# A change to a kernel

A Trainium2 kernel in Tile. Each change is traced through the code before it is run; then its result is given, and at the end why.

## The inputs

The reference program's inputs, by name, type and shape:

~~~text
x: float32 [4, 512, 512]
fside_BxS2xS2_0: float32 [4, 512, 512]
ctx_1024: float32 [4, 512, 256]
L0_attn_in_proj_weight: float32 [2048, 512]
L0_attn_conv1d_weight: float32 [1024, 1, 4]
L0_attn_x_proj_weight: float32 [160, 1024]
L0_attn_dt_proj_weight: float32 [1024, 128]
L0_attn_dt_proj_bias: float32 [1024]
L0_attn_A_log: float32 [1024, 16]
L0_attn_D: float32 [1024]
L0_attn_out_proj_weight: float32 [512, 1024]
L0_ffn_gate_w: float32 [16, 512]
L0_ffn_w1: float32 [16, 128, 512]
L0_ffn_w2: float32 [16, 512, 128]
L0_ffn_w3: float32 [16, 128, 512]
L0_ffn_ws_gate: float32 [512, 512]
L0_ffn_ws_up: float32 [512, 512]
L0_ffn_ws_down: float32 [512, 512]
L0_ffn_shared_gate_w: float32 [1, 512]
~~~

## The kernel

This version passes the check below. Parts that the changes do not touch are left out, as marked.

~~~python
from contextlib import ExitStack
import concourse.bass as bass
import concourse.tile as tile
from concourse import mybir
from concourse.masks import make_identity
from concourse._compat import with_exitstack
F32 = mybir.dt.float32
BF16 = mybir.dt.bfloat16
U32 = mybir.dt.uint32
AF = mybir.ActivationFunctionType
ALU = mybir.AluOpType
AX = mybir.AxisListType
PSUM = bass.MemoryType.PSUM
DRAM = bass.MemoryType.DRAM
P = 128
B = 4
L = 512
DM = 512
NT = L // P
NK = DM // P
DI = 1024
NC = DI // P
DS = 16
DTR = 128
DC = 4
CH = 32
NJ = P // CH
NQ = DI // CH
NQC = P // CH
NG = DS // NJ
NP = 2
NU = NG * NQC // NP
UNITS = [(g + i, p) for g in range(0, NG, 2) for p in range(NQC // NP) for i in range(2)]
GROUPS = [(0, 2), (2, 1), (3, 1)]
BACK_STEPS, FRONT_STEPS, LATE = 165, 110, 100
NB_U = 17
PE, ACT, POOL, SP = "PE", "Activation", "Pool", "SP"
STOP = 1e30
I2 = 256
E = 16
NE = 20
W2 = NK * 2 * P
EPS_LN = 1e-5
EPS_Q = 1e-6
QMAX = 127.0
MAGIC = 12582912.0
def name_of(x):
    return x.tensor.name if hasattr(x, "tensor") else x.name
class Bank:
    def __init__(self, pool, *names):
        self.names, self.held, self.size = [], {}, 0
        self.add(pool, *names)
    def add(self, pool, *names):
        self.names += [(pool, name) for name in names]
        self.size += len(names)
    def take(self, shape, dtype=F32):
        pool, name = self.names.pop(0)
        t = pool.tile(shape, dtype, name=name, tag=name, bufs=1)
        self.held[name_of(t)] = pool, name
        return t
    def done(self, t):
        self.names.append(self.held.pop(name_of(t)))
    def free(self):
        return len(self.names) > 0
    def staged(self, items, product, *stages, freed=1):
        gap = [nothing] * (self.size - freed)
        return staged(items, product, *gap, *stages, every=1 if gap or self.size == freed else freed)
def nothing(item):
    pass
ENGINES_OF = {}
def staged(items, *stages, every=1):
    items = list(items)
    waits = {}
    def step(j):
        for s in reversed(range(len(stages))):
            i, rest = divmod(j - s, every)
            if rest == 0 and 0 <= i < len(items) and stages[s] is not nothing:
                yield s, i
    for j in range((len(items) - 1) * every + len(stages)):
        for s, i in step(j):
            n = PACE.written_so_far()
            waits[i] = stages[s](items[i])
            ENGINES_OF[stages[s].__qualname__] = PACE.engines_since(n)
        after = list(step(j + 1))
        engines = set().union(*(ENGINES_OF.get(stages[s].__qualname__, {"DVE"}) for s, _ in after))
        yield [waits.get(i) for _, i in after] + list(engines)
class Pace:
    FIXED = {"DVE": 60, "Activation": 220, "Pool": 130, "PE": 30, "SP": 60}
    EACH = {"DVE": 1.1, "Activation": 0.92, "Pool": 2.2}
    HOP = 120
    TABLES = {"Exp": 0, "Tanh": 0, "Silu": 1, "Ln": 2}
    SLACK = {"DVE": 200, "Activation": 1500, "Pool": 300, "PE": 4000, "SP": 1000}
    BEHIND = {"DVE": 0, "Activation": 2000, "Pool": 700, "PE": 5500, "SP": 4000}
    def __init__(self, nc):
        self.nc, self.seen, self.table, self.queue = nc, 0, None, 0
        self.engine = dict.fromkeys(self.FIXED, 0)
        self.written, self.read = {}, {}
    def key(self, ap):
        t = ap.bass_ap.tensor
        return t.name, 0 if t.shape[0] == P else ap.bass_ap.offset // (P * DM)
    def take(self, ins):
# ... lines 102 to 110 left out
        keys, outs_ = [self.key(x) for x in ins_], [self.key(x) for x in outs]
        start = max([self.engine[e]] + [self.written.get(k, 0) for k in keys])
        if e != "SP":
            start = max([start] + [max(self.written.get(k, 0), self.read.get(k, 0)) for k in outs_])
        if "DMA" in kind:
            end = start + (950 if e == "Pool" else self.FIXED[e])
# ... lines 117 to 136 left out
        for k in outs_:
            self.written[k] = done
    def update(self):
        ins = self.nc.cur_bb.bb.instructions
        while self.seen < len(ins):
            self.take(ins[self.seen])
            self.seen += 1
    def ready(self, wait):
        if wait is None or isinstance(wait, str):
            return 0
        if callable(wait):
            return 0 if wait() else float("inf")
        if isinstance(wait, (list, tuple)):
            return max([self.ready(w) for w in wait] + [0])
        return self.written.get((name_of(wait), 0), 0)
    def written_so_far(self):
        return len(self.nc.cur_bb.bb.instructions)
    def engines_since(self, n):
        names = {str(x.engine).rsplit(".", 1)[-1] for x in self.nc.cur_bb.bb.instructions[n:]}
        return {e for e in names if e in self.engine}
    def clear(self, wait, late=0):
        self.update()
        now = self.engine["DVE"] + late
        on = engines_in(wait) or {"DVE"}
        return all(self.engine[e] <= now + self.BEHIND[e] for e in on) and self.ready(wait) <= now + min(
            self.SLACK[e] for e in on
        )
def engines_in(wait):
    if isinstance(wait, str):
        return {wait}
    if isinstance(wait, (list, tuple)):
        return set().union(*map(engines_in, wait))
    return set()
def following(b, c, n):
    return (b, c + n) if c + n < NC else (b + 1, c + n - NC)
class Steps:
    def __init__(self, pace, gen):
        self.pace, self.gen, self.wait, self.over, self.written = pace, gen, None, False, 0
        self.due = None
    def go(self):
        if not self.over:
            self.written += 1
            self.wait = next(self.gen, self)
            self.over = self.wait is self
            if self.over:
                self.wait = None
    def go_if_clear(self, due=0):
        if not self.over and self.pace.clear(self.wait, max(0, due - self.written) * LATE):
            self.go()
class Kernel:
    def __init__(self, ctx, tc, args):
# ... lines 188 to 191 left out
        self.const = const = ctx.enter_context(tc.tile_pool(name="const", bufs=1))
        self.dram = ctx.enter_context(tc.tile_pool(name="dram", bufs=1, space=DRAM))
        self.small = ctx.enter_context(tc.tile_pool(name="small", bufs=4))
        self.us = ctx.enter_context(tc.tile_pool(name="us", bufs=NB_U))
        global PACE
        PACE = self.pace = Pace(nc)
        self.ident = const.tile([P, P], F32, name="ident")
        make_identity(nc, self.ident)
        self.identb = const.tile([P, P], BF16, name="identb")
        nc.vector.tensor_copy(self.identb, self.ident)
        self.half = const.tile([P, 4], F32, name="half")
        nc.gpsimd.memset(self.half, 0.5)
        self.mhalf = const.tile([P, 1], F32, name="mhalf")
        nc.gpsimd.memset(self.mhalf, -0.5)
        self.sel = const.tile([P, CH], F32, name="sel")
# ... lines 207 to 209 left out
        T = B * NT
        self.idf = const.tile([P, T, 2], F32, name="idf")
        self.topw = const.tile([P, T, 2], F32, name="topw")
        self.x1 = self.dram.tile([T, P, DM], F32, name="x1")
        self.x2 = self.dram.tile([T, P, DM], F32, name="x2")
        self.x3 = self.dram.tile([T, P, DM], F32, name="x3")
        self.xn_d = [self.dram.tile([n * L, DM], F32, name=f"xn_d{i}") for i, (_, n) in enumerate(GROUPS)]
        self.gz_d = self.dram.tile([B * NC, P, L], F32, name="gz_d")
        self.rows_d = self.dram.tile([B, 2 * DS, L], F32, name="rows_d")
# ... lines 219 to 223 left out
    def ln_stats(self, x):
        nc, small = self.nc, self.small
        stats = small.tile([P, 6], F32, name="ln_stats")
        mv = small.tile([P, 2], F32, name="ln_mv", bufs=8)
        nc.vector.bn_stats(stats, x)
        nc.vector.bn_aggr(mv, stats)
        nc.vector.tensor_scalar_mul(mv[:, 0:1], mv[:, 0:1], -1.0)
        nc.vector.tensor_scalar_add(mv[:, 1:2], mv[:, 1:2], EPS_LN)
        return mv
    def ln_scale(self, mv):
        nc = self.nc
        scale = self.small.tile([P, 2], F32, name="ln_scale", bufs=8)
        nc.gpsimd.tensor_tensor(scale[:, 1:2], mv[:, 1:2], self.mhalf, ALU.pow)
        nc.gpsimd.tensor_mul(scale[:, 0:1], mv[:, 0:1], scale[:, 1:2])
        return scale
    def ln_scaled(self, out, x, scale):
        self.nc.scalar.activation(out, x, AF.Identity, bias=scale[:, 0:1], scale=scale[:, 1:2])
    def transposes(self, tp, x, n):
        for k in range(n):
            self.nc.tensor.transpose(tp[:, k, :], x[:, k * P : (k + 1) * P], self.ident)
    def swish(self, out, t, x):
        self.nc.vector.scalar_tensor_tensor(out, t, 1.0, x, ALU.add, ALU.mult)
    def layernormed(self, b, sb, bank, xnT):
        nc = self.nc
        xs, ln, tp = {}, {}, {}
        def load(t):
            xs[t] = sb.tile([P, DM], F32, name="xin", bufs=4)
            nc.sync.dma_start(xs[t], self.x[b, t * P : (t + 1) * P, :])
        def stats(t):
            ln[t] = self.ln_stats(xs[t])
            return ln[t]
        def scale(t):
            ln[t] = self.ln_scale(ln[t])
            return ln[t]
        def scaled(t):
            self.ln_scaled(xs[t], xs[t], ln[t])
            return xs[t]
        def turn(t):
            tp[t] = bank.take([P, NK, P])
            self.transposes(tp[t], xs[t], NK)
            return tp[t]
        def turned(t):
            nc.scalar.copy(xnT[:, :, t * P : (t + 1) * P], tp[t])
            bank.done(tp[t])
        for t in range(NT):
            load(t)
        yield xs[0]
        for wait in staged(range(NT), stats, scale, scaled, turn, turned):
            yield wait, lambda: bank.free() or any(name_of(x) in bank.held for x in tp.values())
    def in_proj(self, b, bank, xnT, j):
        nc = self.nc
        win = self.win_sb.pop((b, j))
        pj = bank.take([P, L])
        for k in range(NK):
            nc.tensor.matmul(pj, win[:, k, :], xnT[:, k, :], start=(k == 0), stop=(k == NK - 1))
        return pj
    def load_win(self, b, sb, j):
        self.win_sb[b, j] = win = sb.tile([P, NK, P], F32, name="win", bufs=2 if b else 4)
        self.nc.sync.dma_start(win, self.win[j])
    def x_proj_of(self, st, out, part, c):
        w = self.wx_sb[:, :, :DTR] if part == 0 else self.wx_sb[:, :, DTR:]
        self.nc.tensor.matmul(out, w[:, c, :], st["u"][c], start=(c == 0), stop=(c == NC - 1))
    def x_proj(self, st, out, part):
        for c in range(NC):
            self.x_proj_of(st, out, part, c)
    def front(self, b):
        nc, sb, st = self.nc, self.fsb, self.state[b]
        A = self.bank_a
        xnT = sb.tile([P, NK, L], F32, name="xnT", bufs=1)
        yield from self.layernormed(b, sb, A, xnT)
        self.load_win(b, sb, 0)
        self.load_win(b, sb, NC)
        yield lambda: b - 1 in self.started
        for c in range(NC):
# ... lines 298 to 304 left out
            u = self.us.tile([P, L], F32, name="u")
            st["u"].append(u)
            nc.scalar.activation(u, pj, AF.Copy, scale=cw[:, c, DC - 1 : DC])
            v = [None] + [sb.tile([P, L], F32, name=f"tap{j}", tag="xin", bufs=4) for j in range(1, DC)]
# ... lines 309 to 321 left out
            gz = sb.tile([P, L], F32, name="gz", tag="xin", bufs=4)
# ... lines 323 to 339 left out
        dt = self.sb.tile([P, L], F32, name="dt", bufs=1)
# ... lines 341 to 347 left out
        rows = sb.tile([2 * DS, L], F32, name="rows", bufs=1)
# ... lines 349 to 351 left out
        nc.sync.dma_start(self.rows_d[b], rows)
        self.done.add(("rows", b)); print("FRONT",b,getattr(self,"slot",None), self.fronts.written if b else 0)
    def first_front(self, sb, bank):
        nc, st = self.nc, self.state[0]
# ... lines 356 to 365 left out
        def product(c):
            pj[c] = self.in_proj(0, bank, xnT, c)
            self.load_win(0, sb, c + 4)
        def conv(c):
            cw = self.convw_sb
            u = self.us.tile([P, L], F32, name="u")
            nc.scalar.activation(u, pj[c], AF.Copy, scale=cw[:, c, DC - 1 : DC])
            for j in range(1, DC):
                nc.vector.scalar_tensor_tensor(
                    u[:, j:], pj[c][:, : L - j], cw[:, c, DC - 1 - j : DC - j], u[:, j:], ALU.mult, ALU.add
                )
            bank.done(pj[c])
            st["u"].append(u)
        def silu(c):
            nc.scalar.activation(st["u"][c], st["u"][c], AF.Silu, scale=2.0)
        def sums(c):
            self.x_proj_of(st, pdt, 0, c)
            self.x_proj_of(st, pbc[: 2 * DS], 1, c)
        for _ in staged(range(NC), product, conv, silu, nothing, sums):
            pass
        st["dt"] = self.sb.tile([P, L], F32, name="dt", bufs=1)
        nc.scalar.copy(st["dt"], pdt)
        bank.done(pdt)
        rows = sb.tile([2 * DS, L], F32, name="rows", bufs=1)
# ... lines 390 to 395 left out
    def first_gates(self, sb):
        nc = self.nc
        G = self.bank_g
        pz = {}
        def product(c):
            pz[c] = self.in_proj(0, G, self.xnT0, NC + c)
            return pz[c]
        def gate(c):
            if c + 4 < NC:
                self.load_win(0, sb, NC + c + 4)
            pz[c, "g"] = sb.tile([P, L], F32, name="gz0", bufs=3)
            nc.scalar.activation(pz[c, "g"], pz[c], AF.Tanh, scale=0.5)
            return pz[c, "g"]
        def gated(c):
            self.swish(pz[c, "g"], pz[c, "g"], pz[c])
            G.done(pz[c])
            return pz[c, "g"]
        def store(c):
            nc.sync.dma_start(self.gz_d[c], pz[c, "g"])
            self.done.add(("gate", 0, c))
        yield from G.staged(range(NC), product, gate, gated, store, freed=2)
        self.first.close()
    def scan_bc(self, b, g):
        assert ("rows", b) in self.done
        for s in range(2):
            t = self.sb.tile([P, L], F32, name=f"bc{s}{g}", bufs=1)
            src = self.rows_d[b, s * DS : (s + 1) * DS, :].rearrange("(j g) l -> g j l", j=NJ)[g]
            self.nc.sync.dma_start(t, src.unsqueeze(0).to_broadcast([CH, NJ, L]))
            self.state[b]["bc"][s, g] = t
    def delta(self, b, c):
        nc, sb, st = self.nc, self.sb, self.state[b]
        Z = self.bank_a
# ... lines 428 to 433 left out
        e = sb.tile([P, L], F32, name="sp_e", bufs=1)
        w = sb.tile([P, L], F32, name="sp_w", bufs=1)
        r = sb.tile([P, L], F32, name="sp_r", bufs=1)
        dd = sb.tile([P, 2, L], F32, name="dd", bufs=2)
# ... lines 438 to 460 left out
    def spread(self, b, c, p):
        st = self.state[b]
        rep = self.sb.tile([P, NP, 2, L], F32, name="rep", bufs=3)
        for i in range(NP):
            q = p * NP + i
            self.nc.sync.dma_start(
                rep[:, i], st["dd", c][q * CH : (q + 1) * CH].unsqueeze(1).to_broadcast([CH, NJ, 2, L])
            )
        st["rep"][c, p] = rep
    def unit_inputs(self, b, c, n):
        nc, st = self.nc, self.state[b]
        g, p = UNITS[n]
        rep = st["rep"][c, p]
        da = self.pscan.tile([P, NP, L], F32, name="da", bufs=2)
        for i in range(NP):
            q = c * NQC + p * NP + i
            nc.scalar.activation(da[:, i, :], rep[:, i, 0, :], AF.Exp, scale=self.a_sb[:, q, g : g + 1])
        bu = self.sb.tile([P, NP, L], F32, name="bu", bufs=2)
        nc.gpsimd.tensor_mul(bu, st["bc"][0, g].unsqueeze(1).to_broadcast([P, NP, L]), rep[:, :, 1, :])
        st["da"][c, n], st["bu"][c, n] = da, bu
    def unit_scan(self, b, c, n):
        st = self.state[b]
        daf = st["da"][c, n].rearrange("p j l -> p (j l)")
        buf = st["bu"].pop((c, n)).rearrange("p j l -> p (j l)")
        self.nc.vector.tensor_tensor_scan(daf, daf, buf, 0.0, ALU.mult, ALU.add)
    def unit_out(self, b, c, n):
        st = self.state[b]
        g, p = UNITS[n]
        h = self.sb.tile([P, NP, L], F32, name="h", bufs=5)
        self.nc.vector.tensor_mul(h, st["da"].pop((c, n)), st["bc"][1, g].unsqueeze(1).to_broadcast([P, NP, L]))
        st["h"][c, g, p] = h
    def state_sums(self, b, c, g0):
        nc, st = self.nc, self.state[b]
        if g0 == 0:
            st["py"] = self.pscan.tile([P, L], F32, name="py", bufs=1)
            nc.tensor.matmul(st["py"], self.skips.pop((b, c)), st["u"][c], start=True, stop=False)
        py = st["py"]
# ... lines 498 to 506 left out
    def skip(self, b, c):
        if b < B:
            self.skips[b, c] = t = self.sb.tile([P, P], F32, name="skip", bufs=2)
            self.nc.sync.dma_start(t, self.skipw[c])
    def gate(self, b, c):
        st = self.state[b]
        assert ("gate", b, c) in self.done
        st["gz"] = self.sb.tile([P, L], F32, name="gzl", bufs=1)
        self.nc.sync.dma_start(st["gz"], self.gz_d[b * NC + c])
    def gated(self, b, c):
        st = self.state[b]
        self.nc.vector.scalar_tensor_tensor(st["u"][c], st["py"], 0.5, st["gz"], ALU.mult, ALU.mult)
    def back(self, b, G):
        nc, tc, st = self.nc, self.tc, self.state[b]
        with ExitStack() as outer:
            keep = outer.enter_context(tc.tile_pool(name=f"keep{b}", bufs=1, reuse_waits="tile", side="right"))
            xn = keep.tile([P, NT, DM], F32, name="xn")
            with tc.tile_pool(name=f"out{b}", bufs=2, reuse_waits="tile", side="right") as sb:
                wout = sb.tile([P, NC, DM], F32, name="wout", bufs=1)
# ... lines 526 to 530 left out
                def load(t):
                    xr[t] = sb.tile([P, DM], F32, name="xr", bufs=4)
                    nc.sync.dma_start(xr[t], self.x[b, t * P : (t + 1) * P, :])
                def product(t):
                    po[t] = G.take([P, DM])
                    for c in range(NC):
                        nc.tensor.matmul(
                            po[t], st["u"][c][:, t * P : (t + 1) * P], wout[:, c, :], start=(c == 0), stop=(c == NC - 1)
                        )
                    return po[t]
                def added(t):
                    nc.vector.tensor_add(xr[t], xr[t], po[t])
                    G.done(po[t])
                    ln[t] = self.ln_stats(xr[t])
                    return ln[t]
                def scale(t):
                    nc.sync.dma_start(self.x1[b * NT + t], xr[t])
                    ln[t] = self.ln_scale(ln[t])
                    return ln[t]
                def scaled(t):
                    self.ln_scaled(xn[:, t, :], xr[t], ln[t])
                for t in range(NT):
                    load(t)
                    yield
                yield PE, wout, lambda: ("scan", b) in self.done
                yield from G.staged(range(NT), product, added, scale, scaled)
                self.done.add(("out_proj", b))
            with tc.tile_pool(name=f"quant{b}", bufs=2, reuse_waits="tile", side="right") as sb:
                def load(t):
                    nc.sync.dma_start(xr[:, t, :], self.x1[b * NT + t])
                    return xr
                def add(t):
                    nc.gpsimd.tensor_add(xr[:, t, :], xr[:, t, :], xn[:, t, :])
                    return xr
                def store(t):
                    nc.sync.dma_start(self.x2[b * NT + t], xr[:, t, :])
                yield from self.quant_linear(sb, G, xn, self.fsideT[b], DM)
                yield ACT, xn, self.no_table
                self.table = True
# ... lines 570 to 572 left out
                for t in range(NT):
                    nc.gpsimd.tensor_mul(xn[:, t, :I2], xn[:, t, :I2], xn[:, t, I2:])
                    if t % 2:
                        yield xn, POOL
                yield from self.quant_linear(sb, G, xn, self.ctxwT[b], I2)
                xr = sb.tile([P, NT, DM], F32, name="xr2", tag="w", bufs=1)
                yield from staged(range(NT), load, add, store)
        yield from self.moe_front(b, G)
    def quant_linear(self, sb, G, x, wT, width):
        nc, small = self.nc, self.small
        nk = width // P
        amw = small.tile([P, NK], F32, name="amw")[:, :nk]
        amx = small.tile([P, NK], F32, name="amx")[:, :nk]
        w = sb.tile([P, NK, DM], F32, name="w", bufs=1)[:, :nk, :]
        for k in range(nk):
            nc.sync.dma_start(w[:, k, :], wT[k * P : (k + 1) * P, :])
        xT = sb.tile([P, NK, L], F32, name="xT", bufs=1)[:, :nk, :]
        tp = {}
        def turn(k):
            tp[k] = G.take([P, NT, P])
            for t in range(NT):
                nc.tensor.transpose(tp[k][:, t, :], x[:, t, k * P : (k + 1) * P], self.ident)
            return tp[k]
        def largest(k):
            flat = tp[k].rearrange("p t q -> p (t q)")
            nc.vector.tensor_reduce(amx[:, k : k + 1], flat, AX.X, ALU.max, apply_absolute_value=True)
            nc.scalar.copy(xT[:, k, :], flat)
            G.done(tp[k])
            return w
        def largest_w(k):
            nc.vector.tensor_reduce(amw[:, k : k + 1], w[:, k, :], AX.X, ALU.max, apply_absolute_value=True)
        yield PE, x
        yield from G.staged(range(nk), turn, largest, largest_w)
        s = small.tile([P, NK], F32, name="s")[:, :nk]
        rs = small.tile([P, NK], F32, name="rs")[:, :nk]
# ... lines 608 to 617 left out
        ds = sb.tile([P, NK, P], F32, name="ds", bufs=1)
# ... lines 619 to 621 left out
        wsc = small.tile([P, 4], F32, name="wsc")
        rwsc = small.tile([P, 4], F32, name="rwsc")
        xsc = small.tile([P, NT], F32, name="xsc")
        rxsc = small.tile([P, NT], F32, name="rxsc")
        ps = {}
        def scale(sc, rsc):
            nc.vector.tensor_scalar(sc, sc, EPS_Q, 1.0 / QMAX, ALU.max, ALU.mult)
            nc.vector.reciprocal(rsc, sc)
        def scaled(src, d):
            ps = G.take([P, nk, P])
            for k in range(nk):
                nc.tensor.matmul(ps[:, k, :], src[k], d[:, k, :], start=True, stop=True)
            return ps
        def flat(ps):
            return ps.rearrange("p k q -> p (k q)")
        def w_rows(o):
            ps[o] = scaled([w[:, k, o * P : (o + 1) * P] for k in range(nk)], ds)
            return ps[o]
        def w_largest(o):
            nc.vector.tensor_reduce(wsc[:, o : o + 1], flat(ps[o]), AX.X, ALU.max, apply_absolute_value=True)
            G.done(ps[o])
        yield from G.staged(range(4), w_rows, w_largest)
        scale(wsc, rwsc)
        yield ACT, rwsc
        drs = sb.tile([P, NK, P], F32, name="drs", tag="ds", bufs=1)
        for k in range(nk):
            nc.scalar.activation(drs[:, k, :], self.ident, AF.Copy, scale=rs[:, k : k + 1])
        def row_of(cols):
            pr = G.take([P, 4, P])
            for j in range(4):
                nc.tensor.matmul(
                    pr[:, j, :], cols[:, j : j + 1].to_broadcast([P, P]), self.ident, start=True, stop=True
                )
            return pr
        def kept(pr, name):
            out = sb.tile([P, DM], F32, name=name, bufs=1)
            nc.scalar.copy(out, pr.rearrange("p j q -> p (j q)"))
            G.done(pr)
            return out
# ... lines 661 to 667 left out
        wqT = sb.tile([P, NK, DM], BF16, name="wqT", bufs=1)[:, :nk, :]
        xqT = sb.tile([P, NK, L], BF16, name="xqT", bufs=1)[:, :nk, :]
        xq = {}
        def w_scaled(k):
            nc.vector.scalar_tensor_tensor(
                w[:, k, :], w[:, k, :], s[:, k : k + 1], rwsc_row, ALU.mult, ALU.mult
            )
            return w
        def w_magic(k):
            nc.scalar.activation(w[:, k, :], w[:, k, :], AF.Copy, bias=MAGIC)
        def w_integer(k):
            nc.scalar.activation(wqT[:, k, :], w[:, k, :], AF.Copy, bias=-MAGIC)
        def x_rows(t):
            ps[t] = scaled([xT[:, k, t * P : (t + 1) * P] for k in range(nk)], drs)
            return ps[t]
        def x_largest(t):
            one = slice(t, t + 1)
            nc.vector.tensor_reduce(xsc[:, one], flat(ps[t]), AX.X, ALU.max, apply_absolute_value=True)
            scale(xsc[:, one], rxsc[:, one])
            return rxsc
        def x_magic(t):
            nc.scalar.activation(
                x[:, t, DM - width :], flat(ps[t]), AF.Copy, bias=MAGIC, scale=rxsc[:, t : t + 1]
            )
            G.done(ps[t])
        def x_integer(t):
            xq[t] = sb.tile([P, DM], BF16, name="xq")[:, :width]
            nc.scalar.activation(xq[t], x[:, t, DM - width :], AF.Copy, bias=-MAGIC)
            return xq[t]
        def x_turned(t):
            ps[t] = G.take([P, nk, P], BF16)
            for k in range(nk):
                nc.tensor.transpose(ps[t][:, k, :], xq[t][:, k * P : (k + 1) * P], self.identb)
            return ps[t]
        def x_kept(t):
            nc.scalar.copy(xqT[:, :, t * P : (t + 1) * P], ps[t])
            G.done(ps[t])
        yield from G.staged(range(NT), x_rows, x_largest, x_magic, freed=2)
        rounded = staged(range(nk), w_scaled, w_magic, w_integer)
        for wait in G.staged(range(NT), lambda t: None, x_integer, x_turned, x_kept):
            yield wait, next(rounded, None)
        for wait in rounded:
            yield wait
        def product(t):
            ps[t] = G.take([P, DM])
            for k in range(nk):
                nc.tensor.matmul(
                    ps[t], xqT[:, k, t * P : (t + 1) * P], wqT[:, k, :], start=(k == 0), stop=(k == nk - 1)
                )
            return ps[t]
        def out(t):
            nc.vector.scalar_tensor_tensor(x[:, t, :], ps[t], xsc[:, t : t + 1], wsc_row, ALU.mult, ALU.mult)
            G.done(ps[t])
        yield PE, wqT, xqT
        yield from G.staged(range(NT), product, out)
    def moe_front(self, b, G):
        nc, tc = self.nc, self.tc
        group = max(i for i, (first, _) in enumerate(GROUPS) if first <= b)
        first = GROUPS[group][0]
        with tc.tile_pool(name=f"moe{b}", bufs=2, reuse_waits="tile", side="right") as sb:
            gate = sb.tile([P, NK, E + 1], F32, name="gate", bufs=1)
            nc.sync.dma_start(gate, self.gatew)
            xnT = sb.tile([P, NK, L], F32, name="xnT3", bufs=1)
            w2 = sb.tile([P, NE - E, DM], F32, name="ws2", bufs=1)
            ws, xr, ln, ps = {}, {}, {}, {}
            def load(t):
                xr[t] = sb.tile([P, DM], F32, name="xr3", bufs=4)
                nc.sync.dma_start(xr[t], self.x2[b * NT + t])
            def stats(t):
                ln[t] = self.ln_stats(xr[t])
                return ln[t]
            def scale(t):
                ln[t] = self.ln_scale(ln[t])
                return ln[t]
            def scaled(t):
                self.ln_scaled(xr[t], xr[t], ln[t])
                return xr[t]
            def turn(t):
                r = (b - first) * L + t * P
                nc.sync.dma_start(self.xn_d[group][r : r + P, :], xr[t])
                ps[t] = G.take([P, NK, P])
                self.transposes(ps[t], xr[t], NK)
                return ps[t]
            def turned(t):
                nc.scalar.copy(xnT[:, :, t * P : (t + 1) * P], ps[t])
                G.done(ps[t])
            def weights(e):
                if e < NE - E:
                    ws[e] = sb.tile([P, W2], F32, name="ws13")
                    nc.sync.dma_start(ws[e], self.wexp[(E + e) * P : (E + e + 1) * P, :W2])
            for t in range(NT):
                load(t)
            yield xr[0]
            yield from staged(range(NT), stats, scale, scaled, turn, turned)
            weights(0)
            weights(1)
            for e in range(NE - E):
                nc.sync.dma_start(w2[:, e, :], self.wexp[(E + e) * P : (E + e + 1) * P, W2:])
            sg = yield from self.route(sb, G, b, xnT, gate)
            hs = {}
            def up(e):
                ps[e] = G.take([P, L])
                for k in range(NK):
                    o = (2 * k + 1) * P
                    nc.tensor.matmul(ps[e], ws[e][:, o : o + P], xnT[:, k, :], start=(k == 0), stop=(k == NK - 1))
                weights(e + 2)
                return ps[e]
            def gate_of(e):
                ps[e, "g"] = G.take([P, L])
                for k in range(NK):
                    o = 2 * k * P
                    nc.tensor.matmul(
                        ps[e, "g"], ws[e][:, o : o + P], xnT[:, k, :], start=(k == 0), stop=(k == NK - 1)
                    )
                return ps[e, "g"]
            def silu(e):
                hs[e] = sb.tile([P, L], F32, name="hsh", bufs=4)
                nc.scalar.activation(hs[e], ps[e, "g"], AF.Tanh, scale=0.5)
                return hs[e]
            def swish(e):
                self.swish(hs[e], hs[e], ps[e, "g"])
                G.done(ps[e, "g"])
            def times(e):
                nc.vector.scalar_tensor_tensor(hs[e], hs[e], 0.5, ps[e], ALU.mult, ALU.mult)
                G.done(ps[e])
                return hs[e]
            yield from staged(range(NE - E), gate_of, silu, swish, up, times, every=2)
            def down(t):
                ps[t] = G.take([P, DM])
                for e, h in hs.items():
                    nc.tensor.matmul(
                        ps[t], h[:, t * P : (t + 1) * P], w2[:, e, :], start=(e == 0), stop=(e == NE - E - 1)
                    )
                return ps[t], xr[t]
            def add(t):
                nc.vector.scalar_tensor_tensor(xr[t], ps[t], sg[:, t : t + 1], xr[t], ALU.mult, ALU.add)
                G.done(ps[t])
                return xr[t]
            def store(t):
                nc.sync.dma_start(self.x3[b * NT + t], xr[t])
            for t in range(NT):
                load(t)
            yield PE, list(hs.values())
            yield from G.staged(range(NT), down, add, store)
        self.done.add(("moe", b))
    def route(self, sb, G, b, xnT, gate):
# ... lines 814 to 825 left out
        lg = sb.tile([P, NT, E + 1], F32, name="lg")
        nc.vector.tensor_copy(lg, pl[:, :, : E + 1])
        G.done(pl)
        m = sb.tile([P, NT], F32, name="rt_m")
        nc.vector.tensor_reduce(m, lg[:, :, :E], AX.X, ALU.max, negate=True)
        p = sb.tile([P, NT, E + 1], F32, name="rt_p")
# ... lines 832 to 836 left out
        sg = sb.tile([P, NT], F32, name="sg")
# ... lines 838 to 842 left out
        top = sb.tile([P, NT, 8], F32, name="rt_top")
        idx = sb.tile([P, NT, 8], U32, name="rt_idx")
        for t in range(NT):
            nc.vector.max(top[:, t, :], p[:, t, :E])
            nc.vector.max_index(idx[:, t, :], top[:, t, :], p[:, t, :E])
            if t % 2:
                yield
        nc.vector.tensor_copy(self.idf[:, b * NT : (b + 1) * NT, :], idx[:, :, 0:2])
        nc.vector.tensor_add(m, top[:, :, 0], top[:, :, 1])
        nc.vector.reciprocal(m, m)
        nc.vector.tensor_mul(
            self.topw[:, b * NT : (b + 1) * NT, :], top[:, :, 0:2], m.unsqueeze(2).to_broadcast([P, NT, 2])
        )
        self.done.add(("route", b))
        return sg
    def experts(self, sb, group, bank, ahead):
        nc = self.nc
        first, n = GROUPS[group]
        T, t0 = n * NT, first * NT
        NS = 2 * T + E - 1
        yield lambda: ("route", first + n - 1) in self.done
        pos = sb.tile([P, T, 2], U32, name=f"pos{group}", bufs=1)
        tok = sb.tile([P, NS], U32, name=f"tok{group}", bufs=1)
        wrow = sb.tile([P, NS], U32, name=f"wrow{group}", bufs=1)
        yield from self.sort(sb, bank, t0, T, pos, tok, wrow)
        y_d = self.dram.tile([NS * P, DM], F32, name=f"y_d{group}")
        yield from self.expert_tiles(sb, bank, ahead, NS, tok, wrow, self.xn_d[group], y_d)
        yield lambda: ("moe", first + n - 1) in self.done
        xr, ys = {}, {}
        def load(t):
            xr[t] = sb.tile([P, DM], F32, name="xr4", tag="xs")
            nc.sync.dma_start(xr[t], self.x3[t0 + t])
            ys[t] = sb.tile([P, 2, DM], F32, name="yg", tag="wx")
            for i in range(2):
                nc.gpsimd.indirect_dma_start(
                    out=ys[t][:, i, :],
                    out_offset=None,
                    in_=y_d,
                    in_offset=bass.IndirectOffsetOnAxis(ap=pos[:, t, i : i + 1], axis=0),
                )
            return ys[t], xr[t]
        def add(t):
            for i in range(2):
                nc.vector.scalar_tensor_tensor(
                    xr[t], ys[t][:, i, :], self.topw[:, t0 + t, i : i + 1], xr[t], ALU.mult, ALU.add
                )
            return xr[t]
        def store(t):
            b, r = divmod(t0 + t, NT)
            nc.sync.dma_start(self.out[b, r * P : (r + 1) * P, :], xr[t])
        yield from staged(range(T), load, add, store)
    def sort(self, sb, G, t0, T, pos, tok, wrow):
        nc = self.nc
        NS = 2 * T + E - 1
        def iota(name, pattern, base, mult):
            n = 1
            for _, size in pattern:
                n *= size
            t = sb.tile([P, n], F32, name=name, bufs=1)
            nc.gpsimd.iota(
                t, pattern=pattern, base=base, channel_multiplier=mult, allow_small_or_imprecise_dtypes=True
            )
            return t
        iota_e = iota("iota_e", [[1, E]], 0, 0)
        iota_p = iota("iota_p", [[1, P]], 0, 0)
        iota_s = iota("iota_s", [[1, NS]], 0, 0)
        tokf = iota("tokf", [[P, T]], 0, 1)
        lane = iota("lane", [[0, 1]], 0, 1)
        lower = sb.tile([P, P], F32, name="lower", bufs=1)
        nc.gpsimd.memset(lower, 1.0)
        nc.gpsimd.affine_select(lower, lower, [[1, P]], ALU.is_gt, 0.0, base=0, channel_multiplier=-1)
        ones = sb.tile([P, P], F32, name="ones", bufs=1)
        nc.gpsimd.memset(ones, 1.0)
        keep = sb.tile([P, E, T], F32, name="keep", bufs=1)
        nc.gpsimd.memset(keep, 1.0)
        nc.gpsimd.memset(keep[:, :, 0:1], 0.0)
        mk = [sb.tile([P, T, E], F32, name=f"mk{i}", bufs=1) for i in range(2)]
        for i in range(2):
            nc.vector.tensor_tensor(
                mk[i],
                iota_e.unsqueeze(1).to_broadcast([P, T, E]),
                self.idf[:, t0 : t0 + T, i : i + 1].to_broadcast([P, T, E]),
                ALU.is_equal,
            )
        both = sb.tile([P, T, E], F32, name="both", bufs=1)
        nc.vector.tensor_add(both, mk[0], mk[1])
        yield both, G.free
        flat = both.rearrange("p t e -> p (t e)")
        pr = G.take([P, 2, T, E])
        nc.tensor.matmul(pr[:, 0].rearrange("p t e -> p (t e)"), lower, flat, start=True, stop=True)
        nc.tensor.matmul(pr[:, 1].rearrange("p t e -> p (t e)"), ones, flat, start=True, stop=True)
        yield pr
        early = sb.tile([P, T, E], F32, name="early", bufs=1)
        nc.vector.tensor_copy(early, pr[:, 0])
        tot = sb.tile([P, E, T], F32, name="tot", tag="both", bufs=1)
        nc.vector.tensor_copy(tot, pr[:, 1].rearrange("p t e -> p e t"))
        G.done(pr)
        run = sb.tile([P, E, T], F32, name="run", bufs=1)
        nc.vector.tensor_tensor_scan(
# ... lines 942 to 949 left out
        n = sb.tile([P, E], F32, name="n_tiles", bufs=1)
        nc.vector.tensor_scalar(n, run[:, :, T - 1], (P - 1) / 2.0, 1.0 / P, ALU.add, ALU.mult)
        nc.vector.tensor_scalar(n, n, MAGIC, -MAGIC, ALU.add, ALU.add)
        end = sb.tile([P, E], F32, name="end", bufs=1)
        nc.vector.tensor_tensor_scan(end, ones[:, :E], n, 0.0, ALU.mult, ALU.add)
        first = sb.tile([P, E], F32, name="first", bufs=1)
        nc.vector.tensor_sub(first, end, n)
        nc.vector.tensor_scalar_mul(first, first, float(P))
        past = sb.tile([P, NS, E], F32, name="past", tag="wx")
# ... lines 959 to 964 left out
        ex = sb.tile([P, NS], F32, name="ex", bufs=1)
# ... lines 966 to 973 left out
        posf = sb.tile([P, T, 2], F32, name="posf", bufs=1)
# ... lines 975 to 978 left out
        sl = sb.tile([P, T, 2], F32, name="sl", bufs=1)
        nc.vector.tensor_scalar(sl, posf, -(P - 1) / 2.0, 1.0 / P, ALU.add, ALU.mult)
        nc.vector.tensor_scalar(sl, sl, MAGIC, -MAGIC, ALU.add, ALU.add)
        rm = sb.tile([P, T, 2], F32, name="rm", bufs=1)
# ... lines 983 to 985 left out
        for t in range(T):
            for i in range(2):
                at_r = sb.tile([P, P], F32, name="at_r", bufs=2)
                nc.vector.tensor_scalar(at_r, iota_p, rm[:, t, i : i + 1], None, ALU.is_equal)
                at_s = sb.tile([P, NS], F32, name="at_s", bufs=2)
# ... lines 991 to 999 left out
    def expert_tiles(self, sb, bank, ahead, NS, tok, wrow, xn_d, y_d):
        nc = self.nc
        xs, ws = {}, {}
        few = min(ahead, 3)
        def load(s):
            xs[s] = sb.tile([P, DM], F32, name="xs")
# ... lines 1006 to 1011 left out
            ws[s] = sb.tile([P, W2 + DM], F32, name="wx")
# ... lines 1013 to 1018 left out
        def steps(s):
# ... lines 1020 to 1023 left out
            xT = sb.tile([P, NK, P], F32, name="xT", bufs=few)
# ... lines 1025 to 1034 left out
            h = sb.tile([P, P], F32, name="hs", bufs=few)
# ... lines 1036 to 1044 left out
            y = sb.tile([P, DM], F32, name="ys", bufs=few)
# ... lines 1046 to 1051 left out
        while ended < NS:
            while loaded < NS and loaded - ended < ahead:
                load(loaded)
                loaded += 1
            while started < loaded and len(going) < bank.size:
                going.append(Steps(self.pace, steps(started)))
                started += 1
            self.pace.update()
            one = min(going, key=lambda g: self.pace.ready(g.wait))
            yield one.wait
            one.go()
# ... lines 1063 to 1065 left out
    def run(self, ctx):
        nc, tc = self.nc, self.tc
        self.ps = ctx.enter_context(tc.tile_pool(name="ps", bufs=1, space=PSUM, side="right"))
        self.bank_a = Bank(self.ps, "bank_a")
        self.bank_g = Bank(self.ps, "bank_b", "bank_g")
        scan = ExitStack()
        self.pscan = scan.enter_context(tc.tile_pool(name="pscan", bufs=1, space=PSUM))
        w = scan.enter_context(tc.tile_pool(name="w1", bufs=1))
        self.sb = scan.enter_context(tc.tile_pool(name="sb1", bufs=2))
        self.convw_sb = w.tile([P, NC, DC], F32, name="convw_sb")
        nc.sync.dma_start(self.convw_sb, self.convw)
        nc.vector.tensor_scalar_mul(self.convw_sb, self.convw_sb, 0.5)
        self.bdt_sb = w.tile([P, NC], F32, name="bdt_sb")
        nc.sync.dma_start(self.bdt_sb, self.bdt)
        self.a_sb = w.tile([P, NQ, NG], F32, name="a_sb")
        nc.sync.dma_start(self.a_sb, self.alog)
        nc.scalar.activation(self.a_sb, self.a_sb, AF.Exp)
        nc.vector.tensor_scalar(self.a_sb, self.a_sb, -1.0, -1e-27, ALU.mult, ALU.min)
        self.wx_sb = w.tile([P, NC, DTR + 2 * DS], F32, name="wx_sb")
        self.wdt_sb = w.tile([P, DI], F32, name="wdt_sb")
        self.win_sb = {}
        with tc.tile_pool(name="front", bufs=2) as fsb:
            self.fsb = fsb
            self.first = ExitStack()
            sb = self.first.enter_context(tc.tile_pool(name="first", bufs=1))
            self.xnT0 = sb.tile([P, NK, L], F32, name="xnT0", bufs=1)
            bank = Bank(self.ps, "bank_a", "bank_b", "bank_g")
            bank.add(self.pscan, "py")
            self.first_front(sb, bank)
            self.deltas, self.copies = {}, []
            for c in range(2):
                self.steps_of(0, c)
                self.skip(0, c)
            self.end(self.deltas[0, 0])
            for p in range(NQC // NP):
                self.spread(0, 0, p)
            self.copies.append((0, 1, 0))
            self.fronts = Steps(self.pace, (w for b in range(1, B) for w in self.front(b)))
            self.unit_inputs(0, 0, 0)
            pool = ctx.enter_context(ExitStack())
            routed = self.rts = Steps(self.pace, self.first_experts())
            backs = self.bks = Steps(self.pace, self.backs(pool))
            backs.due = lambda slot: BACK_STEPS * max(0, slot / (NC * NU) - 1)
            routed.due = lambda slot: 308 * max(0, slot / (NC * NU) - 3)
            self.fronts.due = lambda slot: FRONT_STEPS * slot / (NC * NU)
            self.scan_batch(0, [Steps(self.pace, self.first_gates(sb))])
            for b in range(1, B - 1):
                self.scan_batch(b, [backs])
            assert self.fronts.over
        self.done.add("fronts")
        self.scan_batch(B - 1, [backs, routed])
        self.finish(B - 1, 0)
        self.finish(B - 1, 1)
        print("SCAN END routed", routed.written)
        scan.close()
        ps = ctx.enter_context(tc.tile_pool(name="ps2", bufs=1, space=PSUM, reuse_waits="tile"))
        self.bank_g.add(ps, "bank_0")
        self.bank_a.add(ps, "bank_1")
        bank = Bank(ps, "bank_2", "bank_3", "bank_4")
        last = ctx.enter_context(tc.tile_pool(name="last", bufs=8, reuse_waits="tile"))
        steps = [backs, routed, Steps(self.pace, self.experts(last, 2, bank, 8))]
        while steps:
            self.table = False
            self.pace.update()
            one = min(steps, key=lambda x: self.pace.ready(x.wait))
            assert self.pace.ready(one.wait) < float("inf")
            one.go()
            if one.over:
                steps.remove(one)
        self.in_order()
    def backs(self, stack):
        for b in range(B):
            if b == B - 2:
                yield lambda: "fronts" in self.done
                self.esb = stack.enter_context(self.tc.tile_pool(name="experts", bufs=2, side="right"))
                self.done.add("pool")
            yield from self.back(b, self.bank_g); print("BACK",b,getattr(self,"slot",None),self.bks.written)
    def first_experts(self):
        yield lambda: "pool" in self.done
        for group in range(2):
            print("ROUTED", self.slot, self.rts.written)
            yield from self.experts(self.esb, group, self.bank_a, 2)
            print("ROUTED", self.slot, self.rts.written)
    def no_table(self):
        return not self.table
    def end(self, steps):
        while not steps.over:
            self.table = False
            steps.go()
    def in_order(self):
        last = {}
        info = mybir.DependencyInfo(mybir.DependencyClass.NoSync, mybir.DependencyReason.DATA)
        for ins in list(self.nc.cur_bb.bb.instructions):
            if type(ins).__name__.startswith("BassTile"):
                continue
            prev = last.get(ins.engine)
            if prev is not None:
                self.tc.add_manual_dep(ins, prev.name, info, reason="order")
            last[ins.engine] = ins
    def finish(self, b, n):
        if n == 0:
            self.state_sums(b, NC - 1, NG // 2)
        elif n == 1:
            self.gated(b, NC - 1)
            self.done.add(("scan", b))
    def scan_batch(self, b, beside):
        self.started.add(b)
        for i in range(NC * NU):
            c, n = divmod(i, NU)
            self.table = False
            self.slot = b * NC * NU + i
            nb, nc = following(b, c, (n + 1) // NU)
            if nb < B:
                self.unit_inputs(nb, nc, (n + 1) % NU)
            if n == 4:
                self.state_sums(b, c, 0)
            if n == 0 and c:
                self.state_sums(b, c - 1, NG // 2)
            if b and not c:
                self.finish(b - 1, n)
            self.more(beside)
            self.unit_scan(b, c, n)
            if n == 1 and c:
                self.gated(b, c - 1)
            self.more(beside)
            self.unit_out(b, c, n)
            if n == 2:
                self.gate(b, c)
                self.steps_of(*following(b, c, 2))
            if n == 5:
                self.skip(*following(b, c, 2))
# ... lines 1197 to 1199 left out
            while self.copies:
                db, dc, p = self.copies[0]
                if db < B:
                    late = (db, dc) == following(b, c, 1) and n == NU - 2 + p or (db, dc) == (b, c)
                    if late:
                        self.end(self.deltas[db, dc])
                    elif not self.deltas[db, dc].over or self.pace.ready(self.state[db]["dd", dc]) > self.pace.engine["DVE"]:
                        break
                    self.spread(db, dc, p)
# ... lines 1209 to 1213 left out
    def steps_of(self, b, c):
        if b < B:
            self.deltas[b, c] = Steps(self.pace, self.delta(b, c))
    def more(self, beside):
        for x in [*self.deltas.values(), self.fronts, *beside, self.fronts, *beside]:
            x.go_if_clear(x.due(self.slot) if x.due else 0)
@with_exitstack
def decoder_layer(ctx: ExitStack, tc: tile.TileContext, args):
    Kernel(ctx, tc, args).run(ctx)
# ... lines 1223 to 1248 left out
def kernel(**inputs):
    import numpy as np
    import concourse.bacc as bacc
    from concourse.bass_utils import run_bass_kernel_spmd
    ins = _laid_out({name: np.asarray(a) for name, a in inputs.items()})
    nc = bacc.Bacc("TRN2", target_bir_lowering=False, num_devices=1)
    args = {
        name: nc.dram_tensor(f"in_{name}", a.shape, mybir.dt.from_np(a.dtype), kind="ExternalInput").ap()
        for name, a in ins.items()
    }
    args["out"] = nc.dram_tensor("out_0", (B, L, DM), F32, kind="ExternalOutput").ap()
# ... lines 1260 to 1264 left out
~~~

## The check

Each version is built for the chip and then run in the instruction-level simulator with its race detector on. The run must end, and the outputs must be finite and agree with the reference within bounds. A version can fail by a data race, a semaphore race, a deadlock, NaN or inf, wrong values, a read of memory that it has not written, or a refusal by the build. The simulator fills memory that was never written with NaN and refuses most reads of bytes that still belong to an earlier tile. Tile gives a tile its slot at its first write; tiles of one tag take their slots in the order in which the code first writes them, while other ready work may be reordered; a deadlock over slots is found when the kernel is built.

## Change 1, to the kernel above

~~~diff
--- before.py
+++ after.py
@@ -31,7 +31,7 @@
 NP = 2
 NU = NG * NQC // NP
 UNITS = [(g + i, p) for g in range(0, NG, 2) for p in range(NQC // NP) for i in range(2)]
-GROUPS = [(0, 2), (2, 1), (3, 1)]
+GROUPS = [(0, 2), (2, 2)]
 BACK_STEPS, FRONT_STEPS, LATE = 165, 110, 100
 NB_U = 17
 PE, ACT, POOL, SP = "PE", "Activation", "Pool", "SP"
@@ -890,7 +890,7 @@
         def store(t):
             b, r = divmod(t0 + t, NT)
             nc.sync.dma_start(self.out[b, r * P : (r + 1) * P, :], xr[t])
-        yield from staged(range(T), load, add, store)
+        yield from staged(range(T), load, *[nothing] * (ahead - 2), add, store)
     def sort(self, sb, G, t0, T, pos, tok, wrow):
         nc = self.nc
         NS = 2 * T + E - 1
@@ -1123,7 +1123,7 @@
         self.bank_a.add(ps, "bank_1")
         bank = Bank(ps, "bank_2", "bank_3", "bank_4")
         last = ctx.enter_context(tc.tile_pool(name="last", bufs=8, reuse_waits="tile"))
-        steps = [backs, routed, Steps(self.pace, self.experts(last, 2, bank, 8))]
+        steps = [backs, routed, Steps(self.pace, self.experts(last, 1, bank, 8))]
         while steps:
             self.table = False
             self.pace.update()
@@ -1142,10 +1142,7 @@
             yield from self.back(b, self.bank_g); print("BACK",b,getattr(self,"slot",None),self.bks.written)
     def first_experts(self):
         yield lambda: "pool" in self.done
-        for group in range(2):
-            print("ROUTED", self.slot, self.rts.written)
-            yield from self.experts(self.esb, group, self.bank_a, 2)
-            print("ROUTED", self.slot, self.rts.written)
+        yield from self.experts(self.esb, 0, self.bank_a, 2)
     def no_table(self):
         return not self.table
     def end(self, steps):
~~~

### Trace

1. Diff, in order.
 - `GROUPS` becomes `[(0, 2), (2, 2)]`. It sizes `xn_d`, picks the group in `moe_front`, and sets `T`, `t0`, `NS` in `experts`.
 - The last `staged` of `experts` gains `ahead - 2` empty stages between `load` and `add`; tags "xs" and "wx".
 - The tail calls `experts(last, 1, bank, 8)` rather than group 2.
 - `first_experts` runs group 0 only; two prints go.

2. Do the `xn_d` rows still match? Two DRAM tiles are made, each with 2*512 = 1024 rows. In `moe_front`, b=2 and b=3 both give group 1, first 2. `r = (b - first) * L + t * P` runs 0..384 for b=2 and 512..896 for b=3, so the last write ends at row 1024. b=0,1 are as before. Every row of group 1 has a writer.

3. Group 1 in `experts`: T=8, t0=8, NS=2*8+15=31. `self.idf[:, t0 : t0 + T, ...]` covers 8..15 of the 16 columns; `topw` goes up to 15. `tokf` spans 0..1023, inside `xn_d`. `divmod(t0 + t, NT)` gives b=2 for t=0..3 and b=3 for t=4..7, so each output row of batches 2 and 3 is stored once. How `tok` and `wrow` fill padding rows is left out, but group 0 has the same T and NS, with nothing printed that depends on the group beyond `t0`.

4. Could the sort begin before routing of batch 2? It waits on `("route", first + n - 1)`, that is ("route", 3). `backs` goes through batches in sequence, so route 2 is written earlier. The combine waits on ("moe", 3), which likewise follows every `x3` store for batches 2 and 3. Tile tracks the data dependencies on those DRAM tiles. Names `pos1`, `tok1`, `wrow1`, `y_d1` occur once each.

5. PSUM: `pr` is [P,2,8,16] fp32 = 1024 bytes, within a 2 KiB bank; each of its two matmuls writes 128 columns.

6. The delayed combine, ahead=8: six empties, so `add` is stage 7 and `store` stage 8. With 8 items there are 7+9 = 16 steps.
 - Step 0: load(0). Step 6: load(6), no add yet. Step 7: add(0), then load(7); eight tiles live in eight slots.
 - Step 8: store(0), add(1); no load, since items end at 7.
 - Step 15: store(7).
 All eight "xs" and eight "wx" tiles fit without reuse among themselves. The first of them replace slots of `expert_tiles`, whose uses are written earlier.
 For ahead=2, `[nothing] * 0` leaves group 0's combine as it was: store(j-2), add(j-1), load(j) over two slots.

7. Does an empty stage upset `staged`? `stages[s] is not nothing` skips it. A step with nothing next yields an empty list, for which `ready` gives `max([] + [0])` = 0. Before add(0), `waits.get(0)` still holds load's `(ys, xr)`. `yg` is [P,2,512] = 4 KiB in a 6 KiB "wx" slot.

8. Can `in_order` close a cycle? On SP, all eight loads precede store(1); store(0) comes at step 8, after load(7). No load needs a later store, because slots suffice. Pool's gathers need only older "wx" readers.

9. Removed work: group 1's former pass in the scan. `routed` is now over sooner; `go_if_clear` checks `self.over`, and the tail's `one.go()` then removes it. It used `bank_a`, shared with `delta`; up to the end of group 0 the sequence is the old one, then it has one user fewer. The tail's assertion holds while group 1 waits for a route, since `backs` has a finite wait: `no_table` sees `self.table = False`.

10. Space in `last`, known bytes: wx 8*6144=49152, xs 16384, xT 6144, hs 1536, ys 6144, sort about 7000: some 86.4 KB. Beside it: us 34816, small and const about 2900, `experts` about 32600, keep 8192, moe about 43000. The sum is near 207900 of about 212,800 bytes. Growth over T=4 is about 1.8 KB (keep, mk0, mk1, both, early, run 256 each, plus small ones). The left-out lines of `sort` and `steps` prevent an exact total, so this remains a possible H.

11. Weighing: indices, waits, slots and banks close. The riskiest new access is the eight-deep gather into "wx", closed by `bufs=8` against T=8. Space is the one open matter, with no printed line exceeding the limit. The forecast is a pass, with a build refusal as the main alternative.

Verdict before the run: it passes the check (chance of passing: 80 in 100).

### Result

The version passed the check.

## Why change 1 passed

A near version deadlocked:

~~~text
DeadlockException: Deadlock detected!
Tile xr4_8714 (needed by I-8715, InstDMACopy from kernel.py::874) is waiting for a slot of tag 'xs' of pool 'experts' (bufs=2); all of that tag's slots are held by xr4_8668, xr4_8677.
Tile yg_8778 (needed by I-8781, InstDMACopy from kernel.py::877) is waiting for a slot of tag 'wx' of pool 'experts' (bufs=2); all of that tag's slots are held by yg_8716, yg_8758.
If the tiles on a line above must be live at the same time, raise bufs= for their tag or give some of them another tag.
  line 1257, in kernel: with tile.TileContext(nc) as tc:
~~~

From that version to this one:

~~~diff
--- before.py
+++ after.py
@@ -891,5 +891,5 @@
             b, r = divmod(t0 + t, NT)
             nc.sync.dma_start(self.out[b, r * P : (r + 1) * P, :], xr[t])
-        yield from staged(range(T), load, *[nothing] * (ahead // 2), add, store)
+        yield from staged(range(T), load, *[nothing] * (ahead - 2), add, store)
     def sort(self, sb, G, t0, T, pos, tok, wrow):
         nc = self.nc
~~~

The place most easily broken is the number of empty stages in `staged(range(T), load, *[nothing] * (ahead - 2), add, store)`. With `ahead - 2` of them, `store` is stage `ahead`. Each step writes its stages in reverse, so `store` of item j - ahead is written before `load` of item j in the same step. At most `ahead` "xs" tiles are then needed at once. Pool "experts" has `bufs=2` for `ahead` 2, and pool "last" has `bufs=8` for `ahead` 8.

With `ahead // 2`, `ahead` 2 gives one empty stage. `store(0)` then belongs to step 3, but `load(2)` to step 2. That third tile fits xr4_8714, waiting for tag 'xs' while xr4_8668 and xr4_8677 hold both slots. The likely other half, which the message does not name, is `store(0)`: it must read xr4_8668 before the slot is free, yet `in_order` puts it behind the third load on SP. yg_8778 is likely a consequence, since yg_8716 waits for an `add` that needs xr4_8714.

The rule comes from the code's writing order, `in_order` and the message: where an order like `in_order` pins both to one queue, a tile's last use must be written before the load that takes its slot. The kernel before the change had no empty stages, so `store(j-2)` preceded `load(j)`.

On a chip. No chip run of this version is shown, and a pass in the simulator leaves that open.

The trace in hindsight. The forecast was right. Step 6 decided it: for `ahead` 2, `[nothing] * 0` keeps store(j-2), add(j-1), load(j) over two slots, and for `ahead` 8 all eight items have a slot. Step 8 adds the SP order that would have made a missing slot fatal. One step was false, without harm to the forecast: step 10 adds keep (8192 bytes) to moe, but `back` calls `moe_front` only after the `with ExitStack() as outer:` block that holds `keep` has ended, so the two pools are never open together, and the known sum beside moe is near 199700 of about 212,800 bytes, not 207900. The recount agrees on NS 31, 16 steps and 1024 bytes for `pr`. Step 10 left space open because of left-out lines in `sort` and `steps`; the build's acceptance settles it. Steps 3 and 6 leaned partly on left-out lines of `sort` and `expert_tiles`; the pass is consistent with both.

To carry over. When empty stages are put between a load and the last use of its tile, count for every caller's slot number whether that last use is still written before the load that reuses the slot, above all where an order like `in_order` pins both to one queue.
